# A change to a kernel

A Trainium2 kernel in raw Bass. Each change is traced through the code before it is run; then its result is given, and at the end why.

## The inputs

From the reference program:

~~~python
kernel_name = 'mk_adj_seq_d1_adj_r2_d3fe24'
_drawn_inputs = setup_inputs
def setup_inputs(seed: int=0):
    np.random.seed(seed)
    _w = jnp.asarray
    def _rec_inputs():
        import jax
        import jax.numpy as jnp
        _gk = jax.random.key(seed)
        x = -0.000929 + 1 * jax.random.normal(jax.random.fold_in(_gk, 1), (4096, 128), jnp.float32)
        _a = jax.random.bernoulli(jax.random.fold_in(_gk, 2), 0.00390625, (4096, 4096))
        _a = jnp.logical_or(_a, jnp.swapaxes(_a, -1, -2))
        _a = jnp.logical_or(_a, jnp.eye(4096, dtype=bool))
        adj = _a.astype(jnp.int32)
        return (x, adj)
    x, adj = _rec_inputs()
    def _L0_gnn_setup():
        import jax, jax.numpy as jnp
        import numpy as np
        DIM = 128
        HEADS = 8
        DIM_FF = 512
        N = 2048
        HEAD_DIM = DIM // HEADS
        SCALE = HEAD_DIM ** (-0.5)
        def layer_norm(x, gamma, beta, eps=1e-05):
            mu = jnp.mean(x, axis=-1, keepdims=True)
            var = jnp.var(x, axis=-1, keepdims=True)
            return (x - mu) * jax.lax.rsqrt(var + eps) * gamma + beta
        key = jax.random.key(seed)
        ks = jax.random.split(key, 8)
        x = jax.random.normal(ks[0], (N, DIM), dtype=jnp.float32)
        adj = jax.random.randint(ks[1], (N, N), 0, 2, dtype=jnp.int32)
        adj = adj.at[jnp.arange(N), jnp.arange(N)].set(1)
        s = 1.0 / np.sqrt(DIM)
        w_qkv = jax.random.normal(ks[2], (DIM, 3 * DIM), dtype=jnp.float32) * s
        w_proj = jax.random.normal(ks[3], (DIM, DIM), dtype=jnp.float32) * s
        b_proj = jnp.zeros((DIM,), jnp.float32)
        w1 = jax.random.normal(ks[4], (DIM, DIM_FF), dtype=jnp.float32) * s
        b1 = jnp.zeros((DIM_FF,), jnp.float32)
        w2 = jax.random.normal(ks[5], (DIM_FF, DIM), dtype=jnp.float32) / np.sqrt(DIM_FF)
        b2 = jnp.zeros((DIM,), jnp.float32)
        g1 = jnp.ones((DIM,), jnp.float32)
        be1 = jnp.zeros((DIM,), jnp.float32)
        g2 = jnp.ones((DIM,), jnp.float32)
        be2 = jnp.zeros((DIM,), jnp.float32)
        return {'x': x, 'adj': adj, 'w_qkv': w_qkv, 'w_proj': w_proj, 'b_proj': b_proj, 'w1': w1, 'b1': b1, 'w2': w2, 'b2': b2, 'g1': g1, 'be1': be1, 'g2': g2, 'be2': be2}
    _L0_gnn_all = _L0_gnn_setup()
    _L0_gnn_in = {k: v for k, v in _L0_gnn_all.items() if k in ('w_qkv', 'w_proj', 'b_proj', 'w1', 'b1', 'w2', 'b2', 'g1', 'be1', 'g2', 'be2')}
    del _L0_gnn_all
    return {'x': x, 'adj': adj, 'L0_gnn_w_qkv': _L0_gnn_in['w_qkv'], 'L0_gnn_w_proj': _L0_gnn_in['w_proj'], 'L0_gnn_b_proj': _L0_gnn_in['b_proj'], 'L0_gnn_w1': _L0_gnn_in['w1'], 'L0_gnn_b1': _L0_gnn_in['b1'], 'L0_gnn_w2': _L0_gnn_in['w2'], 'L0_gnn_b2': _L0_gnn_in['b2'], 'L0_gnn_g1': _L0_gnn_in['g1'], 'L0_gnn_be1': _L0_gnn_in['be1'], 'L0_gnn_g2': _L0_gnn_in['g2'], 'L0_gnn_be2': _L0_gnn_in['be2']}
def setup_inputs(seed=0):
    import zlib
    import numpy as np
    out = dict(_drawn_inputs(seed))
    spreads = {'L0_gnn_b_proj': (0.0, 0.1),
     'L0_gnn_b1': (0.0, 0.1),
     'L0_gnn_b2': (0.0, 0.1),
     'L0_gnn_g1': (1.0, 0.2),
     'L0_gnn_be1': (0.0, 0.1),
     'L0_gnn_g2': (1.0, 0.2),
     'L0_gnn_be2': (0.0, 0.1)}
    factors = {}
    for name, (base, spread) in spreads.items():
        noise = np.random.default_rng([zlib.crc32(name.encode()), seed]).standard_normal(out[name].shape)
        drawn = base * np.exp(spread * noise) if base else spread * noise
        out[name] = jnp.asarray(drawn.astype(out[name].dtype))
    for name, factor in factors.items():
        out[name] = (out[name] * factor).astype(out[name].dtype)
    return out
~~~

## The kernel

This version passes the check below. Parts that the changes do not touch are left out, as marked.

~~~python
import numpy as np
import concourse.bass as bass
from concourse import mybir
from contextlib import ExitStack
F32 = mybir.dt.float32
BF16 = mybir.dt.bfloat16
FP8 = mybir.dt.float8e4
I32 = mybir.dt.int32
ALU = mybir.AluOpType
ACT = mybir.ActivationFunctionType
AX = mybir.AxisListType
N, DIM, HEADS, DIM_FF = 4096, 128, 8, 512
HD = DIM // HEADS
SCALE = HD ** -0.5
EPS = 1e-5
BIG = 2.0 ** 100
TILE = 512
TILES = N // TILE
SUB = TILE // 128
SUBS = N // 128
MB = N // 128
CHUNKS = N // 512
Q_PART = [0, 0, 1, 1, 0, 2]
K_PART = [0, 1, 0, 1, 2, 0]
STACK = HD * len(Q_PART)
KROWS = STACK + 3
PAIR = 2
HG = 2
GROUPS = HG * MB
EXPS = GROUPS * 2
ROWS = SUB * HEADS * CHUNKS
LAG = 2
SLOTS = 7
FC = DIM_FF // 128
ROW_START, ROW_END = 4, 59
POOL_MASK = (7, 11, 15, 19, 23)
ROW_LESS = {**{g: 4 for g in range(4, 11)}, **{g: 3 for m in POOL_MASK for g in (m, m + MB)}, 11: 0, 13: 1, 38: 0}
ADJ_W = 1024
ADJ_C = N // ADJ_W
FILL_B = {1 + h: ("q", h) for h in range(HEADS)}
# ... lines 41 to 44 left out
FILL_C = {37: ("sum", 0)}
FILL_D = {10: ("sum", 1), 12: ("proj",), 18: ("h2t",), 20: ("up", 0), 21: ("up", 1), 24: ("up", 2), 25: ("up", 3),
          32: ("down",)}
CONVERT = {}
for _j, _steps in enumerate([(0, 1, 2, 3), (21, 22, 25, 26), (33, 34, 35, 36), (47, 49, 50, 53)]):
    CONVERT.update({g: (_j + 1, f) for f, g in enumerate(_steps)})
SPLIT = {21: 0, 33: 1, 47: 2, 59: 3}
assert len({**FILL_B, **FILL_C, **FILL_D}) == len(FILL_B) + len(FILL_C) + len(FILL_D)
NB, ND = len(FILL_B), len(FILL_C) + len(FILL_D)
SQRT_STEP = 14
GELU_STEP = 28
STORE_STEP = 36
SEEN_STEP = 50
ITEMS = HEADS * (1 + CHUNKS)
FIRST_STEPS = HEADS * (2 + CHUNKS)
FIRST_MASKS = {18 + 3 * n: n for n in range(ADJ_C * SUB)}
FIRST_FILLS = len(FIRST_MASKS) + 2 * SUB
def fills_before(i):
    if isinstance(i, int):
        if i == 0:
            return FIRST_FILLS
        return FIRST_FILLS + NB * min(i, TILES - 1) + len(FILL_C) * i + len(FILL_D) * (i - 1)
    return i * (NB + ND) + (FIRST_FILLS - len(FILL_D))
def fill_plan(b, c, d):
    steps = {**(FILL_B if b else {}), **(FILL_C if c else {}), **(FILL_D if d else {})}
    return {g: (n, steps[g]) for n, g in enumerate(sorted(steps))}
def pool_masked(m):
    return m in POOL_MASK
POOL_PAIRS = {}
# ... lines 74 to 77 left out
NP = len(POOL_PAIRS)
OTHER_PAIRS = {}
# ... lines 80 to 83 left out
NO = len(OTHER_PAIRS)
assert not pool_masked(MB - 1) and not pool_masked(0)
def row_units(g):
    free = [k for k in range(ROW_START, ROW_END) if k not in ROW_LESS]
    spread = ROWS - sum(ROW_LESS.values())
    first = sum(n for k, n in ROW_LESS.items() if k < g) + spread * sum(k < g for k in free) // len(free)
    if g in ROW_LESS:
        return list(range(first, first + ROW_LESS[g]))
    if g not in free:
        return []
    return list(range(first, first + spread * (free.index(g) + 1) // len(free) - spread * free.index(g) // len(free)))
TURNS_OF_6 = next(n for n in range(0, EXPS, 6) if (EXPS - n) % 7 == 0)
PLACE = [n % 6 if n < TURNS_OF_6 else (n - TURNS_OF_6) % 7 for n in range(EXPS)]
def slot(g, q):
    return PLACE[2 * g + q]
def last_user(g, q):
    n = 2 * g + q
    return next(k for k in range(n - 1, n - EXPS, -1) if PLACE[k] == PLACE[n]) // 2
def run_iterations(eng, body, pairs=(TILES - 2) // 2):
    body(0, 0, True, True, False)
    with eng.Fori(0, pairs) as pair:
        body(2 * pair + 1, 1, True, True, True)
        body(2 * pair + 2, 0, True, True, True)
    for i in range(2 * pairs + 1, TILES - 1):
        body(i, i % 2, True, True, True)
    body(TILES - 1, 1, False, True, True)
    body(TILES, 0, False, False, True)
def program(nc, x, adj, w_qkv, w_proj, b_proj, w1, b1, w2, b2, g1, be1, g2, be2, const, out):
    with ExitStack() as ctx:
        def sb(name, shape, dt):
            return ctx.enter_context(nc.sbuf_tensor(name, shape, dt))
        def sem(name):
            return ctx.enter_context(nc.semaphore(name))
        xnT_dram = nc.dram_tensor("xnT_dram", (TILES, DIM, TILE), F32, kind="Internal").ap()
        k_stack = sb("k_stack", [KROWS, HEADS, N], BF16)
        q_stack = [sb(f"q_stack{p}", [KROWS, HEADS, TILE], BF16) for p in range(2)]
# ... lines 120 to 122 left out
        adj_in = sb("adj_in", [128, 2, ADJ_W], I32)
        row_mask = sb("row_mask", [128, 2, N], BF16)
        ident = sb("ident", [128, 128], F32)
        sum_sel = sb("sum_sel", [128, 128], F32)
        part_coef = sb("part_coef", [128, 4], F32)
        ident_bf = sb("ident_bf", [128, 128], BF16)
        neg_ident = sb("neg_ident", [128, 128], BF16)
        wq_rep = sb("wq_rep", [DIM, HEADS, STACK], F32)
# ... lines 131 to 142 left out
        row_max = sb("row_max", [128, SUB, HEADS, CHUNKS], F32)
        neg_max = sb("neg_max", [128, SUB, HEADS], F32)
        max_part = sb("max_part", [128, SUB, HEADS, 3], BF16)
        max_rest = sb("max_rest", [128, SUB, HEADS], F32)
# ... lines 147 to 157 left out
        wk_rep = probs[:, 4, 0:HEADS * STACK].rearrange("p (h r) -> p h r", r=STACK)
        wqkv = probs[:, 5, 0:3 * DIM]
# ... lines 160 to 165 left out
        first_mask = [row_mask[:, 0, :], row_mask[:, 1, :], late_mask[:, 0, :], late_mask[:, 1, :]]
        score_ps = ctx.enter_context(nc.psum_tensor("score_ps", [128, 4, 512], F32))
        row_ps = ctx.enter_context(nc.psum_tensor("row_ps", [128, 2, 512], F32))
        pv_ps = ctx.enter_context(nc.psum_tensor("pv_ps", [128, 512], F32))
        aux_ps = ctx.enter_context(nc.psum_tensor("aux_ps", [128, 512], F32))
        aux_bf = aux_ps[:, :].bitcast(BF16)
        consts_in, x_first, x_in, w_in, wp_in = sem("consts_in"), sem("x_first"), sem("x_in"), sem("w_in"), sem("wp_in")
        wp_clear, set_up, k_ones, w_rep = sem("wp_clear"), sem("set_up"), sem("k_ones"), sem("w_rep")
        ln1_step, xnT_ready, xnT_stored = sem("ln1_step"), sem("xnT_ready"), [sem(f"xnT_stored{p}") for p in range(2)]
        stage_full, v_done = sem("stage_full"), sem("v_done")
        item_full, hi_done, rest_done, mid_done, item_done = (sem("item_full"), sem("hi_done"), sem("rest_done"),
                                                              sem("mid_done"), sem("item_done"))
        scores_bounded, exps_bounded = sem("scores_bounded"), sem("exps_bounded")
        probs_masked, gelu_done, pv_clear = sem("probs_masked"), sem("gelu_done"), sem("pv_clear")
        adj_loaded = [sem(f"adj_loaded{p}") for p in range(2)]
        mask_done, neg_max_done, split_step = sem("mask_done"), sem("neg_max_done"), sem("split_step")
        xq_loaded, q_hi_done, q_mid_done, q_done = sem("xq_loaded"), sem("q_hi_done"), sem("q_mid_done"), sem("q_done")
        row_full, row_done = sem("row_full"), sem("row_done")
        score_full, probs_done, pv_done, attn_ready = (sem("score_full"), sem("probs_done"), sem("pv_done"),
                                                       sem("attn_ready"))
        aux_full, aux_free = sem("aux_full"), sem("aux_free")
# ... lines 187 to 189 left out
        LN_STEPS = 3 * SUB + 2
        LN_STATS = 2 * SUB + 2
        def layer_norm_stats(wait_chain, chain, src):
            for s in range(SUB):
                nc.vector.bn_stats(stats[:, s, :], src[:, s, :]).then_inc(chain, 1)
            wait_chain(SUB)
            settled(nc.vector)
            for s in range(SUB):
                nc.vector.bn_aggr(mean_var[:, s, :], stats[:, s, :]).then_inc(chain, 1)
            wait_chain(2 * SUB)
            nc.vector.tensor_scalar(inv_var[:, :], mean_var[:, :, 1], EPS, None, ALU.add).then_inc(chain, 1)
            wait_chain(2 * SUB + 1)
            nc.vector.reciprocal(inv_var[:, :], inv_var[:, :]).then_inc(chain, 1)
        def layer_norm_apply(chain, src, dst):
            for s in range(SUB):
                nc.vector.tensor_scalar(dst[:, s, :], src[:, s, :], mean_var[:, s, 0:1], rstd[:, s:s + 1],
                                        ALU.subtract, ALU.mult).then_inc(chain, 1)
        def settled(eng):
            eng.sem_inc(passed[eng.engine], 1)
        block = ctx.enter_context(nc.Block())
        @block.sync
        def _(sp):
            x_view = x.rearrange("(t p) d -> p t d", p=128)
            sp.dma_start(x_all[:, 0:SUB, :], x_view[:, 0:SUB, :]).then_inc(x_first, 16)
            sp.dma_start(wqkv, w_qkv).then_inc(w_in, 16)
            sp.dma_start(ident[:, :], const[:, 0:128]).then_inc(consts_in, 16)
            sp.dma_start(sum_sel[:, :], const[:, 128:256]).then_inc(consts_in, 16)
            sp.dma_start(part_coef[:, :], const[:, 256:260]).then_inc(consts_in, 16)
            with nc.allow_non_contiguous_dma(reason="small vectors onto partitions"):
                for n, v in enumerate((g1, be1, g2, be2)):
                    sp.dma_start(gb[:, n:n + 1], v.rearrange("(p a) -> p a", a=1)).then_inc(consts_in, 16)
                sp.dma_start(b1_col[:, :], b1.rearrange("(f p) -> p f", p=128)).then_inc(consts_in, 16)
            sp.dma_start(x_all[:, SUB:, :], x_view[:, SUB:, :]).then_inc(x_in, 16)
            def load_adj(n, c, half):
                sp.dma_start(adj_in[:, half, :], adj[bass.ts(n, 128), c * ADJ_W:(c + 1) * ADJ_W])\
                  .then_inc(adj_loaded[half], 16)
            load_adj(0, 0, 0)
            load_adj(1, 0, 1)
            sp.wait_ge(wp_clear, 1)
            for h in range(HEADS):
                r = 32 * (h % 4)
                sp.dma_start(wp_pad[r:r + HD, h // 4, :], w_proj[h * HD:(h + 1) * HD, :]).then_inc(wp_in, 16)
            sp.dma_start(wp_pad[HD:HD + 1, 0, :], b_proj.rearrange("(a d) -> a d", a=1)).then_inc(wp_in, 16)
            sp.dma_start(w1_sb[:, :], w1).then_inc(wp_in, 16)
            sp.dma_start(w2_sb[:, :, :], w2.rearrange("(f p) d -> p f d", p=128)).then_inc(wp_in, 16)
            sp.dma_start(b2_row[:, :], b2.rearrange("(a d) -> a d", a=1)).then_inc(wp_in, 16)
            for k in range(2, SUB * ADJ_C):
                sp.wait_ge(mask_done, k - 1)
                load_adj(k % SUB, k // SUB, k % 2)
            with sp.Fori(SUB, SUBS) as n:
                for c in range(ADJ_C):
                    sp.wait_ge(mask_done, n * ADJ_C + (c - 1))
                    load_adj(n, c, c % 2)
        @block.gpsimd
        def _(pool):
            nc.gpsimd.memset(wp_pad[:, :, :], 0.0).then_inc(wp_clear, 1)
            nc.gpsimd.memset(ones_row[:, :], 1.0).then_inc(set_up, 1)
            nc.gpsimd.memset(v_ones[:, :, :, HD:HD + 1], 1.0).then_inc(k_ones, 1)
            pool.wait_ge(k_ones, 1)
            two_ones = float(np.array([0x3F803F80], np.uint32).view(np.float32)[0])
            nc.gpsimd.memset(k_stack[STACK:KROWS, :, :].rearrange("r h n -> r (h n)").bitcast(F32),
                             two_ones).then_inc(k_ones, 1)
            pool.wait_ge(k_ones, 2)
            def convert(target, c, half, times):
                pool.wait_ge(adj_loaded[half], 16 * times)
                settled(pool)
                nc.gpsimd.tensor_scalar(target[:, c * ADJ_W:(c + 1) * ADJ_W], adj_in[:, half, :],
                                        0.0, -BIG, ALU.is_equal, ALU.mult).then_inc(mask_done, 1)
            def split_max(n, place):
                pool.wait_ge(neg_max_done, n + 1)
                settled(pool)
                full, rest, part = neg_max[:, place, :], max_rest[:, place, :], max_part[:, place, :, :]
                nc.gpsimd.tensor_copy(part[:, :, 0], full).then_inc(split_step, 1)
                pool.wait_ge(split_step, n * 5 + 1)
                settled(pool)
                nc.gpsimd.tensor_tensor(rest, full, part[:, :, 0], ALU.subtract).then_inc(split_step, 1)
                pool.wait_ge(split_step, n * 5 + 2)
                settled(pool)
                nc.gpsimd.tensor_copy(part[:, :, 1], rest).then_inc(split_step, 1)
                pool.wait_ge(split_step, n * 5 + 3)
                settled(pool)
                nc.gpsimd.tensor_tensor(rest, rest, part[:, :, 1], ALU.subtract).then_inc(split_step, 1)
                pool.wait_ge(split_step, n * 5 + 4)
                settled(pool)
                nc.gpsimd.tensor_copy(part[:, :, 2], rest).then_inc(split_step, 1)
            for n in range(ITEMS):
                blk, h = n // HEADS, n % HEADS
                dst = q_stack[0][0:STACK, h, :] if blk == 0 else k_stack[0:STACK, h, 512 * (blk - 1):512 * blk]
                pool.wait_ge(mid_done, n + 1)
                nc.gpsimd.tensor_tensor(dst, item_rest[n % 2], item_mid[n % 2], ALU.add).then_inc(item_done, 1)
                k = (n - 3) // 3
                if n % 3 == 0 and 0 <= k < SUB * ADJ_C:
                    convert(first_mask[k % SUB], k // SUB, k % 2, k // 2 + 1)
            for j in range(SUB):
                split_max(j, j)
            def mask_probs(i, par, g):
                for q in range(2):
                    pool.wait_ge(exps_bounded, i * NP + (POOL_PAIRS[g, q] + 1))
                    view = probs[:, slot(g, q), :].rearrange("p (a n) -> p a n", a=PAIR)
                    keep = mask_t[par][:, g % MB, :].unsqueeze(1).broadcast_to([128, PAIR, TILE])
                    settled(pool)
                    nc.gpsimd.tensor_tensor(view, view, keep, ALU.mult).then_inc(probs_masked, 1)
            def convert_next(i, j, f):
                if f == 0:
                    pool.wait_ge(neg_max_done, (i + 1) * SUB + (j - 1))
                convert(row_mask[:, j % 2, :], f, f % 2,
                        (i + 1) * (SUB * ADJ_C // 2) + (j * (ADJ_C // 2) + f // 2 + 1))
            def body(i, par, b, c, d):
                for g in range(GROUPS):
                    if c and g >= 1 and pool_masked((g - 1) % MB):
                        mask_probs(i, par, g - 1)
                    if b and g in SPLIT:
                        split_max((i + 1) * SUB + SPLIT[g], SPLIT[g] % 2)
                    if b and g in CONVERT and not (isinstance(i, int) and i == TILES - 2 and CONVERT[g][0] == SUB):
                        convert_next(i, *CONVERT[g])
            for f in range(ADJ_C):
                convert_next(0, 0, f)
            run_iterations(pool, body, (TILES - 4) // 2)
        @block.scalar
        def _(act):
            act.wait_ge(consts_in, 16 * 8)
            act.wait_ge(k_ones, 1)
            def store_mask(dest, f, j):
                src = aux_bf.rearrange("p (a m n) -> p a m n", a=2, m=4)
                dst = dest[:, 8 * f:8 * f + 8, 128 * j:128 * (j + 1)].rearrange("p (a m) n -> p a m n", a=2)
                theirs = [a for a in range(2) if pool_masked(8 * f + 4 * a + 3)]
                assert sum(pool_masked(8 * f + m) for m in range(8)) == len(theirs)
                settled(act)
                if theirs == [0, 1]:
                    nc.scalar.activation(dst[:, :, 0:3, :], src[:, :, 0:3, :], ACT.Copy, scale=-1.0 / BIG,
                                         saturate=False)
                    last = nc.scalar.activation(dst[:, :, 3, :], src[:, :, 3, :], ACT.Copy, scale=1.0 / BIG,
                                                bias=1.0, saturate=False)
                else:
                    ours = 8 - len(theirs)
                    src, dst = aux_bf.rearrange("p (m n) -> p m n", m=8), dest[:, 8 * f:8 * f + 8, 128 * j:128 * (j + 1)]
                    last = nc.scalar.activation(dst[:, 0:ours, :], src[:, 0:ours, :], ACT.Copy, scale=-1.0 / BIG,
                                                saturate=False)
                    if theirs:
                        assert theirs == [1]
                        last = nc.scalar.activation(dst[:, 7, :], src[:, 7, :], ACT.Copy, scale=1.0 / BIG,
                                                    bias=1.0, saturate=False)
                last.then_inc(aux_free, 1)
            def store_shift(dest, half, j):
                nc.scalar.copy(dest[STACK:KROWS, 4 * half:4 * half + 4, 128 * j:128 * (j + 1)],
                               aux_ps[STACK:KROWS, :].rearrange("p (h n) -> p h n", h=4)).then_inc(aux_free, 1)
            def root(c):
                act.wait_ge(ln1_step, c * LN_STEPS + LN_STATS)
                nc.scalar.activation(rstd[:, :], inv_var[:, :], ACT.Sqrt).then_inc(rstd_done, 1)
            def transposed_rows(c):
                act.wait_ge(stage_full, 2 * c + 1)
                if c >= 3:
                    act.wait_ge(xnT_stored[c % 2], 16 * ((c - 1) // 2))
                nc.scalar.activation(xnT[c % 2], pv_ps[:, :], ACT.Identity, scale=gb[:, 0:1],
                                     bias=gb[:, 1:2]).then_inc(xnT_ready, 1)
                if c > 0:
                    act.wait_ge(xnT_ready, c + 1)
                    act.dma_start(xnT_dram[c], xnT[c % 2]).then_inc(xnT_stored[c % 2], 16)
            root(0)
            transposed_rows(0)
            for st in range(FIRST_STEPS):
                c, k = st // HEADS, st % HEADS
                if k == 0 and 1 <= c < CHUNKS:
# ... lines 353 to 374 left out
                if st in FIRST_MASKS:
                    n = FIRST_MASKS[st]
                    act.wait_ge(aux_full, n + 1)
                    store_mask(mask_t[0], n // SUB, n % SUB)
            for n in range(2 * SUB):
                act.wait_ge(aux_full, len(FIRST_MASKS) + n + 1)
                store_shift(q_stack[0], n % 2, n // 2)
            act.wait_ge(xnT_stored[0], 16 * (TILES // 2 - 1))
            act.wait_ge(xnT_stored[1], 16 * (TILES // 2))
            x_view = x.rearrange("(t s p) d -> t p s d", p=128, s=SUB)
            out_view = out.rearrange("(t s p) d -> t p s d", p=128, s=SUB)
            def tile_of(view, t):
                return view[t] if isinstance(t, int) else view[bass.ds(t, 1)].rearrange("a p s d -> p (a s) d")
            def exp_bounded(i, g, q):
                act.wait_ge(scores_bounded, i * NP + (POOL_PAIRS[g, q] + 1))
                nc.scalar.activation(probs[:, slot(g, q), :], probs[:, slot(g, q), :], ACT.Exp,
                                     scale=-1.0).then_inc(exps_bounded, 1)
# ... lines 392 to 459 left out
            act.wait_ge(out_stored, 16 * TILES)
        @block.vector
        def _(dve):
            dve.wait_ge(w_in, 16)
            for r in range(len(Q_PART)):
                nc.vector.tensor_scalar(wq_rep[:, :, HD * r:HD * (r + 1)],
                                        wqkv[:, 0:DIM].rearrange("p (h d) -> p h d", d=HD), SCALE, None,
                                        ALU.mult).then_inc(w_rep, 1)
                nc.vector.tensor_copy(wk_rep[:, :, HD * r:HD * (r + 1)],
                                      wqkv[:, DIM:2 * DIM].rearrange("p (h d) -> p h d", d=HD)).then_inc(w_rep, 1)
            dve.wait_ge(consts_in, 16 * 8)
            nc.vector.tensor_copy(ident_bf[:, :], ident[:, :]).then_inc(w_rep, 1)
            nc.vector.tensor_scalar(neg_ident[:, :], ident[:, :], -BIG, None, ALU.mult).then_inc(w_rep, 1)
            def stats1(c):
                if c == 1:
                    dve.wait_ge(x_in, 16)
                layer_norm_stats(lambda k: dve.wait_ge(ln1_step, c * LN_STEPS + k), ln1_step,
                                 x_all[:, c * SUB:(c + 1) * SUB, :])
            def apply1(c):
                dve.wait_ge(rstd_done, c + 1)
                if c >= 2:
                    dve.wait_ge(stage_full, 2 * (c - 2) + 1)
                layer_norm_apply(ln1_step, x_all[:, c * SUB:(c + 1) * SUB, :], xn_rows[c % 2])
            def row_maximum(total, j, h, ch, mask, slot):
                settled(dve)
                nc.vector.tensor_tensor_reduce(
                    out=masked_out[:, (total - 1) % 2, :], in0=row_ps[:, (total - 1) % 2, :],
                    in1=mask[:, ch * 512:(ch + 1) * 512], scale=1.0, scalar=-3.0e38,
                    op0=ALU.add, op1=ALU.max, accum_out=row_max[:, slot, h, ch:ch + 1]).then_inc(row_done, 1)
            dve.wait_ge(x_first, 16)
            stats1(0)
            apply1(0)
            for st in range(FIRST_STEPS):
                blk, h = st // HEADS, st % HEADS
                if 1 <= st <= ITEMS:
                    n = st - 1
                    dve.wait_ge(hi_done, n + 1)
                    if n >= 2:
                        dve.wait_ge(item_done, n - 1)
                    nc.vector.tensor_tensor(item_rest[n % 2], score_ps[0:STACK, n % 4, :], item_hi[n % 2],
                                            ALU.add).then_inc(rest_done, 1)
                if blk >= 2:
                    ch = blk - 2
                    for j in range(SUB):
                        u = ch * (HEADS * SUB) + h * SUB + j
                        dve.wait_ge(row_full, u + 1)
                        if h == 0:
                            dve.wait_ge(mask_done, ch // 2 * SUB + j + 1)
                        row_maximum(u + 1, j, h, ch, first_mask[j], j)
                if h == 1 and blk + 1 < CHUNKS:
                    stats1(blk + 1)
                if h == 6 and blk + 1 < CHUNKS:
                    apply1(blk + 1)
            dve.wait_ge(v_done, CHUNKS)
            nc.vector.memset(pv_ps[:, :], 0.0).then_inc(pv_clear, 1)
            dve.wait_ge(row_done, ROWS)
            for j in range(SUB):
                nc.vector.tensor_reduce(neg_max[:, j, :], row_max[:, j, :, :], AX.X, ALU.max,
                                        negate=True).then_inc(neg_max_done, 1)
            def maximum(i, u):
                j, h, ch = u // (HEADS * CHUNKS), u // CHUNKS % HEADS, u % CHUNKS
                if h == 0 and ch == 0:
                    dve.wait_ge(neg_max_done, (i + 1) * SUB + (j - 1))
                dve.wait_ge(row_full, (i + 1) * ROWS + (u + 1))
                if h == 0 and ch % 2 == 0:
                    dve.wait_ge(mask_done, (i + 1) * (SUB * ADJ_C) + (j * ADJ_C + ch // 2 + 1))
                row_maximum(u + 1, j, h, ch, row_mask[:, j % 2, :], j % 2)
                if u % (HEADS * CHUNKS) == HEADS * CHUNKS - 1:
                    dve.wait_ge(split_step, (i + 1) * (5 * SUB) + 5 * (j - 1))
                    dve.wait_ge(row_done, (i + 1) * ROWS + (u + 1))
                    nc.vector.tensor_reduce(neg_max[:, j % 2, :], row_max[:, j % 2, :, :], AX.X, ALU.max,
                                            negate=True).then_inc(neg_max_done, 1)
# ... lines 532 to 581 left out
        def _(pe):
            pe.wait_ge(consts_in, 16 * 8)
            pe.wait_ge(w_rep, 2 * len(Q_PART) + 2)
            def transpose_mask(mask, f):
                for m in range(8):
                    last = nc.tensor.transpose(aux_bf[:, 128 * m:128 * (m + 1)],
                                               mask[:, (8 * f + m) * 128:(8 * f + m + 1) * 128], ident_bf[:, :])
                last.then_inc(aux_full, 1)
            def transpose_shift(slot, half):
                for k in range(4):
                    last = nc.tensor.matmul(aux_ps[STACK:KROWS, 128 * k:128 * (k + 1)],
                                            max_part[:, slot, 4 * half + k, :], ident_bf[:, :], start=True, stop=True)
                last.then_inc(aux_full, 1)
            def transpose_rows(c):
                pe.wait_ge(ln1_step, (c + 1) * LN_STEPS)
                pe.wait_ge(v_done, c)
                for s in range(SUB):
                    last = nc.tensor.transpose(pv_ps[:, 128 * s:128 * (s + 1)], xn_rows[c % 2][:, s, :], ident[:, :])
                last.then_inc(stage_full, 1)
            def first_row_scores(ch, h):
                pe.wait_ge(item_done, HEADS * (ch + 1) + h + 1)
                for j in range(SUB):
                    u = ch * (HEADS * SUB) + h * SUB + j
                    if u >= 2:
                        pe.wait_ge(row_done, u - 1)
                    nc.tensor.matmul(row_ps[:, u % 2, :], q_stack[0][0:STACK, h, 128 * j:128 * (j + 1)],
                                     k_stack[0:STACK, h, ch * 512:(ch + 1) * 512], start=True, stop=True)\
                      .then_inc(row_full, 1)
            transpose_rows(0)
            for st in range(FIRST_STEPS):
# ... lines 612 to 614 left out
                if st < ITEMS:
# ... lines 616 to 618 left out
                        pe.wait_ge(rest_done, st - 3)
                    nc.tensor.matmul(score_ps[0:STACK, st % 4, :], (wq_rep if blk == 0 else wk_rep)[:, h, :],
                                     xnT[chunk % 2], start=True, stop=True).then_inc(item_full, 1)
                if blk >= 2:
                    first_row_scores(blk - 2, h)
                if h == 4 and blk < CHUNKS:
                    pe.wait_ge(xnT_ready, blk + 1)
                    for s in range(SUB):
                        last = nc.tensor.matmul(pv_ps[:, 128 * s:128 * (s + 1)],
# ... lines 628 to 630 left out
                if st in FIRST_MASKS:
                    n = FIRST_MASKS[st]
                    if n > 0:
                        pe.wait_ge(aux_free, n)
                    pe.wait_ge(mask_done, n + 1)
                    transpose_mask(first_mask[n % SUB], n // SUB)
            for n in range(2 * SUB):
                pe.wait_ge(aux_free, len(FIRST_MASKS) + n)
                pe.wait_ge(split_step, 5 * (n // 2 + 1))
                transpose_shift(n // 2, n % 2)
            pe.wait_ge(k_ones, 2)
            pe.wait_ge(v_done, TILES)
            pe.wait_ge(pv_clear, 1)
            pe.wait_ge(wp_in, 16 * (3 + HEADS + 1))
            pe.wait_ge(set_up, 1)
            def row_scores(i, nxt, u):
                j, h, ch = u // (HEADS * CHUNKS), u // CHUNKS % HEADS, u % CHUNKS
                if j == 0 and ch == 0:
                    pe.wait_ge(q_done, i * HEADS + (h + 1))
                pe.wait_ge(row_done, (i + 1) * ROWS + (u - 1))
                nc.tensor.matmul(row_ps[:, u % 2, :], q_stack[nxt][0:STACK, h, 128 * j:128 * (j + 1)],
                                 k_stack[0:STACK, h, ch * 512:(ch + 1) * 512], start=True, stop=True)\
                  .then_inc(row_full, 1)
# ... lines 654 to 692 left out
            def fill(i, nxt, base, pos, what):
# ... lines 694 to 701 left out
                    return transpose_mask(row_mask[:, j % 2, :], f)
                elif what[0] == "shift":
                    _, j, half = what
                    pe.wait_ge(split_step, (i + 1) * (5 * SUB) + 5 * (j + 1))
                    return transpose_shift(j % 2, half)
                elif what[0] == "sum":
                    pe.wait_ge(attn_ready, i * HG + (1 if what[1] == 0 else 0))
                    last = nc.tensor.matmul(aux_ps[:, :], sum_sel[:, :], attn[:, what[1], :], start=True, stop=True)
                elif what[0] == "proj":
# ... lines 711 to 740 left out
                    def row_run(a, b):
                        for u in rows[a:b]:
                            row_scores(i, nxt, u)
# ... lines 744 to 759 left out
def constants():
    c = np.zeros((128, 260), np.float32)
    c[:, 0:128] = np.eye(128)
    for col in range(128):
        c[32 * (col // 32) + HD, 128 + col] = 1.0
    for r in range(STACK):
        c[r, 256] = -1.0 if Q_PART[r // HD] >= 1 else 0.0
        c[r, 257] = -1.0 if Q_PART[r // HD] == 2 else 0.0
        c[r, 258] = -1.0 if K_PART[r // HD] >= 1 else 0.0
        c[r, 259] = -1.0 if K_PART[r // HD] == 2 else 0.0
    return c
def kernel(**inputs):
# ... lines 772 to 778 left out
    args = [nc.dram_tensor(n, a.shape, mybir.dt.from_np(a.dtype), kind="ExternalInput").ap()
            for n, a in arrays.items()]
    out = nc.dram_tensor("out", (N, DIM), F32, kind="ExternalOutput").ap()
# ... lines 782 to 785 left out
~~~

## The check

Each version is built for the chip and then run in the instruction-level simulator with its race detector on. The run must end, and the outputs must be finite and agree with the reference within bounds. A version can fail by a data race, a semaphore race, a deadlock, NaN or inf, wrong values, a read of memory that it has not written, or a refusal by the build. The simulator fills memory that was never written with NaN and refuses most reads of bytes that still belong to an earlier tile. The race detector takes semaphore waits and drains, with what follows from them, as order. Queue order serves between TensorE's matmuls and transposes, except in the row-tile case below; on another engine it does not order a compute instruction's write after an earlier compute instruction's read, whatever the distance. It also counts as data races, when nothing orders them, two engines on one PSUM bank and 32-partition quadrant, reads included; two matmuls from different row tiles of one tiling mode into one bank and quadrant; and two Pool instructions in which different Q7 cores both read or both write the same 16 partitions, the cores being counted from each operand's start partition. A wait on an engine's compute instruction covers its earlier compute instructions. Most reads of SBUF or PSUM bytes last written under another tensor's name are refused, padding included.

## Change 1, to the kernel above

~~~diff
--- before.py
+++ after.py
@@ -29,6 +29,7 @@
 GROUPS = HG * MB
 EXPS = GROUPS * 2
 ROWS = SUB * HEADS * CHUNKS
+SPLIT_OPS = 5
 LAG = 2
 SLOTS = 7
 FC = DIM_FF // 128
@@ -56,9 +57,17 @@
 STORE_STEP = 36
 SEEN_STEP = 50
 ITEMS = HEADS * (1 + CHUNKS)
-FIRST_STEPS = HEADS * (2 + CHUNKS)
-FIRST_MASKS = {18 + 3 * n: n for n in range(ADJ_C * SUB)}
-FIRST_FILLS = len(FIRST_MASKS) + 2 * SUB
+ROW_LAG = 4
+FIRST_STEPS = ITEMS + ROW_LAG
+FIRST_FILLS = ADJ_C * SUB
+FIRST_MASKS = {18 + 3 * n: n for n in range(FIRST_FILLS)}
+DVE_MASKS = {3: 2, 5: 3}
+POOL_FIRST_MASKS = {10 + 4 * k: 4 + k for k in range(FIRST_FILLS - 4)}
+POOL_NEXT_MASKS = {60: 0, 64: 1, 68: 2}
+POOL_ONES = {11 + 8 * h: h for h in range(HEADS)}
+def first_rows(st):
+    n = st - ROW_LAG
+    return (n % HEADS, n // HEADS - 1) if n >= HEADS else (None, None)
 def fills_before(i):
     if isinstance(i, int):
         if i == 0:
@@ -175,6 +184,7 @@
         stage_full, v_done = sem("stage_full"), sem("v_done")
         item_full, hi_done, rest_done, mid_done, item_done = (sem("item_full"), sem("hi_done"), sem("rest_done"),
                                                               sem("mid_done"), sem("item_done"))
+        shift_full, shift_stored = sem("shift_full"), sem("shift_stored")
         scores_bounded, exps_bounded = sem("scores_bounded"), sem("exps_bounded")
         probs_masked, gelu_done, pv_clear = sem("probs_masked"), sem("gelu_done"), sem("pv_clear")
         adj_loaded = [sem(f"adj_loaded{p}") for p in range(2)]
@@ -209,8 +219,12 @@
         block = ctx.enter_context(nc.Block())
         @block.sync
         def _(sp):
+            def load_adj(n, c, half):
+                sp.dma_start(adj_in[:, half, :], adj[bass.ts(n, 128), c * ADJ_W:(c + 1) * ADJ_W])\
+                  .then_inc(adj_loaded[half], 16)
             x_view = x.rearrange("(t p) d -> p t d", p=128)
             sp.dma_start(x_all[:, 0:SUB, :], x_view[:, 0:SUB, :]).then_inc(x_first, 16)
+            load_adj(0, 0, 0)
             sp.dma_start(wqkv, w_qkv).then_inc(w_in, 16)
             sp.dma_start(ident[:, :], const[:, 0:128]).then_inc(consts_in, 16)
             sp.dma_start(sum_sel[:, :], const[:, 128:256]).then_inc(consts_in, 16)
@@ -220,11 +234,10 @@
                     sp.dma_start(gb[:, n:n + 1], v.rearrange("(p a) -> p a", a=1)).then_inc(consts_in, 16)
                 sp.dma_start(b1_col[:, :], b1.rearrange("(f p) -> p f", p=128)).then_inc(consts_in, 16)
             sp.dma_start(x_all[:, SUB:, :], x_view[:, SUB:, :]).then_inc(x_in, 16)
-            def load_adj(n, c, half):
-                sp.dma_start(adj_in[:, half, :], adj[bass.ts(n, 128), c * ADJ_W:(c + 1) * ADJ_W])\
-                  .then_inc(adj_loaded[half], 16)
-            load_adj(0, 0, 0)
             load_adj(1, 0, 1)
+            for k in range(2, 4):
+                sp.wait_ge(mask_done, k - 1)
+                load_adj(k % SUB, k // SUB, k % 2)
             sp.wait_ge(wp_clear, 1)
             for h in range(HEADS):
                 r = 32 * (h % 4)
@@ -233,7 +246,7 @@
             sp.dma_start(w1_sb[:, :], w1).then_inc(wp_in, 16)
             sp.dma_start(w2_sb[:, :, :], w2.rearrange("(f p) d -> p f d", p=128)).then_inc(wp_in, 16)
             sp.dma_start(b2_row[:, :], b2.rearrange("(a d) -> a d", a=1)).then_inc(wp_in, 16)
-            for k in range(2, SUB * ADJ_C):
+            for k in range(4, SUB * ADJ_C):
                 sp.wait_ge(mask_done, k - 1)
                 load_adj(k % SUB, k // SUB, k % 2)
             with sp.Fori(SUB, SUBS) as n:
@@ -245,43 +258,54 @@
             nc.gpsimd.memset(wp_pad[:, :, :], 0.0).then_inc(wp_clear, 1)
             nc.gpsimd.memset(ones_row[:, :], 1.0).then_inc(set_up, 1)
             nc.gpsimd.memset(v_ones[:, :, :, HD:HD + 1], 1.0).then_inc(k_ones, 1)
-            pool.wait_ge(k_ones, 1)
             two_ones = float(np.array([0x3F803F80], np.uint32).view(np.float32)[0])
-            nc.gpsimd.memset(k_stack[STACK:KROWS, :, :].rearrange("r h n -> r (h n)").bitcast(F32),
-                             two_ones).then_inc(k_ones, 1)
-            pool.wait_ge(k_ones, 2)
             def convert(target, c, half, times):
                 pool.wait_ge(adj_loaded[half], 16 * times)
                 settled(pool)
                 nc.gpsimd.tensor_scalar(target[:, c * ADJ_W:(c + 1) * ADJ_W], adj_in[:, half, :],
                                         0.0, -BIG, ALU.is_equal, ALU.mult).then_inc(mask_done, 1)
+            def split(full, rest, part, start):
+                nc.gpsimd.tensor_copy(part[0], full).then_inc(split_step, 1)
+                pool.wait_ge(split_step, start + 1)
+                settled(pool)
+                nc.gpsimd.tensor_tensor(rest, full, part[0], ALU.subtract).then_inc(split_step, 1)
+                pool.wait_ge(split_step, start + 2)
+                settled(pool)
+                nc.gpsimd.tensor_copy(part[1], rest).then_inc(split_step, 1)
+                pool.wait_ge(split_step, start + 3)
+                settled(pool)
+                nc.gpsimd.tensor_tensor(rest, rest, part[1], ALU.subtract).then_inc(split_step, 1)
+                pool.wait_ge(split_step, start + 4)
+                settled(pool)
+                nc.gpsimd.tensor_copy(part[2], rest).then_inc(split_step, 1)
+            def split_first():
+                pool.wait_ge(neg_max_done, SUB)
+                split(neg_max[:, :, :], max_rest[:, :, :], [max_part[:, :, :, k] for k in range(3)], 0)
             def split_max(n, place):
                 pool.wait_ge(neg_max_done, n + 1)
                 settled(pool)
-                full, rest, part = neg_max[:, place, :], max_rest[:, place, :], max_part[:, place, :, :]
-                nc.gpsimd.tensor_copy(part[:, :, 0], full).then_inc(split_step, 1)
-                pool.wait_ge(split_step, n * 5 + 1)
-                settled(pool)
-                nc.gpsimd.tensor_tensor(rest, full, part[:, :, 0], ALU.subtract).then_inc(split_step, 1)
-                pool.wait_ge(split_step, n * 5 + 2)
-                settled(pool)
-                nc.gpsimd.tensor_copy(part[:, :, 1], rest).then_inc(split_step, 1)
-                pool.wait_ge(split_step, n * 5 + 3)
-                settled(pool)
-                nc.gpsimd.tensor_tensor(rest, rest, part[:, :, 1], ALU.subtract).then_inc(split_step, 1)
-                pool.wait_ge(split_step, n * 5 + 4)
-                settled(pool)
-                nc.gpsimd.tensor_copy(part[:, :, 2], rest).then_inc(split_step, 1)
+                split(neg_max[:, place, :], max_rest[:, place, :], [max_part[:, place, :, k] for k in range(3)],
+                      n * SPLIT_OPS - (SUB - 1) * SPLIT_OPS)
             for n in range(ITEMS):
                 blk, h = n // HEADS, n % HEADS
                 dst = q_stack[0][0:STACK, h, :] if blk == 0 else k_stack[0:STACK, h, 512 * (blk - 1):512 * blk]
                 pool.wait_ge(mid_done, n + 1)
                 nc.gpsimd.tensor_tensor(dst, item_rest[n % 2], item_mid[n % 2], ALU.add).then_inc(item_done, 1)
-                k = (n - 3) // 3
-                if n % 3 == 0 and 0 <= k < SUB * ADJ_C:
+                if n in POOL_FIRST_MASKS:
+                    k = POOL_FIRST_MASKS[n]
+                    if k == 4:
+                        pool.wait_ge(mask_done, 4)
                     convert(first_mask[k % SUB], k // SUB, k % 2, k // 2 + 1)
-            for j in range(SUB):
-                split_max(j, j)
+                if n in POOL_NEXT_MASKS:
+                    f = POOL_NEXT_MASKS[n]
+                    pool.wait_ge(row_done, (2 * f + 2) * HEADS * SUB)
+                    convert(row_mask[:, 0, :], f, f % 2, SUB * ADJ_C // 2 + f // 2 + 1)
+                if n in POOL_ONES:
+                    pool.wait_ge(item_done, n + 1)
+                    nc.gpsimd.memset(k_stack[STACK:KROWS, POOL_ONES[n], :].bitcast(F32), two_ones).then_inc(k_ones, 1)
+                    pool.wait_ge(k_ones, 2 + POOL_ONES[n])
+            split_first()
+            convert(row_mask[:, 0, :], ADJ_C - 1, (ADJ_C - 1) % 2, SUB * ADJ_C // 2 + (ADJ_C - 1) // 2 + 1)
             def mask_probs(i, par, g):
                 for q in range(2):
                     pool.wait_ge(exps_bounded, i * NP + (POOL_PAIRS[g, q] + 1))
@@ -302,13 +326,9 @@
                         split_max((i + 1) * SUB + SPLIT[g], SPLIT[g] % 2)
                     if b and g in CONVERT and not (isinstance(i, int) and i == TILES - 2 and CONVERT[g][0] == SUB):
                         convert_next(i, *CONVERT[g])
-            for f in range(ADJ_C):
-                convert_next(0, 0, f)
             run_iterations(pool, body, (TILES - 4) // 2)
         @block.scalar
         def _(act):
-            act.wait_ge(consts_in, 16 * 8)
-            act.wait_ge(k_ones, 1)
             def store_mask(dest, f, j):
                 src = aux_bf.rearrange("p (a m n) -> p a m n", a=2, m=4)
                 dst = dest[:, 8 * f:8 * f + 8, 128 * j:128 * (j + 1)].rearrange("p (a m) n -> p a m n", a=2)
@@ -346,6 +366,8 @@
                     act.wait_ge(xnT_ready, c + 1)
                     act.dma_start(xnT_dram[c], xnT[c % 2]).then_inc(xnT_stored[c % 2], 16)
             root(0)
+            act.wait_ge(consts_in, 16 * 8)
+            act.wait_ge(k_ones, 1)
             transposed_rows(0)
             for st in range(FIRST_STEPS):
                 c, k = st // HEADS, st % HEADS
@@ -376,9 +398,12 @@
                     n = FIRST_MASKS[st]
                     act.wait_ge(aux_full, n + 1)
                     store_mask(mask_t[0], n // SUB, n % SUB)
-            for n in range(2 * SUB):
-                act.wait_ge(aux_full, len(FIRST_MASKS) + n + 1)
-                store_shift(q_stack[0], n % 2, n // 2)
+            for j in range(SUB):
+                act.wait_ge(shift_full, j + 1)
+                nc.scalar.copy(q_stack[0][STACK:KROWS, :, 128 * j:128 * (j + 1)],
+                               score_ps[STACK:KROWS, 2 * (j % 2):2 * (j % 2) + 2, :]
+                               .rearrange("p b n -> p (b n)").rearrange("p (h n) -> p h n", h=HEADS))\
+                  .then_inc(shift_stored, 1)
             act.wait_ge(xnT_stored[0], 16 * (TILES // 2 - 1))
             act.wait_ge(xnT_stored[1], 16 * (TILES // 2))
             x_view = x.rearrange("(t s p) d -> t p s d", p=128, s=SUB)
@@ -460,16 +485,6 @@
             act.wait_ge(out_stored, 16 * TILES)
         @block.vector
         def _(dve):
-            dve.wait_ge(w_in, 16)
-            for r in range(len(Q_PART)):
-                nc.vector.tensor_scalar(wq_rep[:, :, HD * r:HD * (r + 1)],
-                                        wqkv[:, 0:DIM].rearrange("p (h d) -> p h d", d=HD), SCALE, None,
-                                        ALU.mult).then_inc(w_rep, 1)
-                nc.vector.tensor_copy(wk_rep[:, :, HD * r:HD * (r + 1)],
-                                      wqkv[:, DIM:2 * DIM].rearrange("p (h d) -> p h d", d=HD)).then_inc(w_rep, 1)
-            dve.wait_ge(consts_in, 16 * 8)
-            nc.vector.tensor_copy(ident_bf[:, :], ident[:, :]).then_inc(w_rep, 1)
-            nc.vector.tensor_scalar(neg_ident[:, :], ident[:, :], -BIG, None, ALU.mult).then_inc(w_rep, 1)
             def stats1(c):
                 if c == 1:
                     dve.wait_ge(x_in, 16)
@@ -486,9 +501,25 @@
                     out=masked_out[:, (total - 1) % 2, :], in0=row_ps[:, (total - 1) % 2, :],
                     in1=mask[:, ch * 512:(ch + 1) * 512], scale=1.0, scalar=-3.0e38,
                     op0=ALU.add, op1=ALU.max, accum_out=row_max[:, slot, h, ch:ch + 1]).then_inc(row_done, 1)
+            def first_masks(k):
+                dve.wait_ge(adj_loaded[k % 2], 16 * (k // 2 + 1))
+                nc.vector.tensor_scalar(first_mask[k % SUB][:, 0:ADJ_W], adj_in[:, k % 2, :],
+                                        0.0, -BIG, ALU.is_equal, ALU.mult).then_inc(mask_done, 1)
             dve.wait_ge(x_first, 16)
             stats1(0)
+            first_masks(0)
             apply1(0)
+            dve.wait_ge(w_in, 16)
+            for r in range(len(Q_PART)):
+                nc.vector.tensor_scalar(wq_rep[:, :, HD * r:HD * (r + 1)],
+                                        wqkv[:, 0:DIM].rearrange("p (h d) -> p h d", d=HD), SCALE, None,
+                                        ALU.mult).then_inc(w_rep, 1)
+                nc.vector.tensor_copy(wk_rep[:, :, HD * r:HD * (r + 1)],
+                                      wqkv[:, DIM:2 * DIM].rearrange("p (h d) -> p h d", d=HD)).then_inc(w_rep, 1)
+            dve.wait_ge(consts_in, 16 * 8)
+            nc.vector.tensor_copy(ident_bf[:, :], ident[:, :]).then_inc(w_rep, 1)
+            nc.vector.tensor_scalar(neg_ident[:, :], ident[:, :], -BIG, None, ALU.mult).then_inc(w_rep, 1)
+            first_masks(1)
             for st in range(FIRST_STEPS):
                 blk, h = st // HEADS, st % HEADS
                 if 1 <= st <= ITEMS:
@@ -498,14 +529,16 @@
                         dve.wait_ge(item_done, n - 1)
                     nc.vector.tensor_tensor(item_rest[n % 2], score_ps[0:STACK, n % 4, :], item_hi[n % 2],
                                             ALU.add).then_inc(rest_done, 1)
-                if blk >= 2:
-                    ch = blk - 2
+                if st in DVE_MASKS:
+                    first_masks(DVE_MASKS[st])
+                rh, ch = first_rows(st)
+                if rh is not None:
                     for j in range(SUB):
-                        u = ch * (HEADS * SUB) + h * SUB + j
+                        u = ch * (HEADS * SUB) + rh * SUB + j
                         dve.wait_ge(row_full, u + 1)
-                        if h == 0:
+                        if rh == 0:
                             dve.wait_ge(mask_done, ch // 2 * SUB + j + 1)
-                        row_maximum(u + 1, j, h, ch, first_mask[j], j)
+                        row_maximum(u + 1, j, rh, ch, first_mask[j], j)
                 if h == 1 and blk + 1 < CHUNKS:
                     stats1(blk + 1)
                 if h == 6 and blk + 1 < CHUNKS:
@@ -513,9 +546,8 @@
             dve.wait_ge(v_done, CHUNKS)
             nc.vector.memset(pv_ps[:, :], 0.0).then_inc(pv_clear, 1)
             dve.wait_ge(row_done, ROWS)
-            for j in range(SUB):
-                nc.vector.tensor_reduce(neg_max[:, j, :], row_max[:, j, :, :], AX.X, ALU.max,
-                                        negate=True).then_inc(neg_max_done, 1)
+            nc.vector.tensor_reduce(neg_max[:, :, :], row_max[:, :, :, :], AX.X, ALU.max,
+                                    negate=True).then_inc(neg_max_done, SUB)
             def maximum(i, u):
                 j, h, ch = u // (HEADS * CHUNKS), u // CHUNKS % HEADS, u % CHUNKS
                 if h == 0 and ch == 0:
@@ -525,7 +557,7 @@
                     dve.wait_ge(mask_done, (i + 1) * (SUB * ADJ_C) + (j * ADJ_C + ch // 2 + 1))
                 row_maximum(u + 1, j, h, ch, row_mask[:, j % 2, :], j % 2)
                 if u % (HEADS * CHUNKS) == HEADS * CHUNKS - 1:
-                    dve.wait_ge(split_step, (i + 1) * (5 * SUB) + 5 * (j - 1))
+                    dve.wait_ge(split_step, SPLIT_OPS * (1 + i * SUB + (j - 1)))
                     dve.wait_ge(row_done, (i + 1) * ROWS + (u + 1))
                     nc.vector.tensor_reduce(neg_max[:, j % 2, :], row_max[:, j % 2, :, :], AX.X, ALU.max,
                                             negate=True).then_inc(neg_max_done, 1)
@@ -587,18 +619,18 @@
                     last = nc.tensor.transpose(aux_bf[:, 128 * m:128 * (m + 1)],
                                                mask[:, (8 * f + m) * 128:(8 * f + m + 1) * 128], ident_bf[:, :])
                 last.then_inc(aux_full, 1)
-            def transpose_shift(slot, half):
+            def transpose_shift(bank, slot, half):
                 for k in range(4):
-                    last = nc.tensor.matmul(aux_ps[STACK:KROWS, 128 * k:128 * (k + 1)],
+                    last = nc.tensor.matmul(bank[STACK:KROWS, 128 * k:128 * (k + 1)],
                                             max_part[:, slot, 4 * half + k, :], ident_bf[:, :], start=True, stop=True)
-                last.then_inc(aux_full, 1)
+                return last
             def transpose_rows(c):
                 pe.wait_ge(ln1_step, (c + 1) * LN_STEPS)
                 pe.wait_ge(v_done, c)
                 for s in range(SUB):
                     last = nc.tensor.transpose(pv_ps[:, 128 * s:128 * (s + 1)], xn_rows[c % 2][:, s, :], ident[:, :])
                 last.then_inc(stage_full, 1)
-            def first_row_scores(ch, h):
+            def first_row_scores(h, ch):
                 pe.wait_ge(item_done, HEADS * (ch + 1) + h + 1)
                 for j in range(SUB):
                     u = ch * (HEADS * SUB) + h * SUB + j
@@ -619,8 +651,8 @@
                         pe.wait_ge(rest_done, st - 3)
                     nc.tensor.matmul(score_ps[0:STACK, st % 4, :], (wq_rep if blk == 0 else wk_rep)[:, h, :],
                                      xnT[chunk % 2], start=True, stop=True).then_inc(item_full, 1)
-                if blk >= 2:
-                    first_row_scores(blk - 2, h)
+                if first_rows(st)[0] is not None:
+                    first_row_scores(*first_rows(st))
                 if h == 4 and blk < CHUNKS:
                     pe.wait_ge(xnT_ready, blk + 1)
                     for s in range(SUB):
@@ -634,11 +666,15 @@
                         pe.wait_ge(aux_free, n)
                     pe.wait_ge(mask_done, n + 1)
                     transpose_mask(first_mask[n % SUB], n // SUB)
-            for n in range(2 * SUB):
-                pe.wait_ge(aux_free, len(FIRST_MASKS) + n)
-                pe.wait_ge(split_step, 5 * (n // 2 + 1))
-                transpose_shift(n // 2, n % 2)
-            pe.wait_ge(k_ones, 2)
+            pe.wait_ge(split_step, SPLIT_OPS)
+            for j in range(SUB):
+                if j >= 2:
+                    pe.wait_ge(shift_stored, j - 1)
+                for half in range(2):
+                    last = transpose_shift(score_ps[:, 2 * (j % 2) + half, :], j, half)
+                last.then_inc(shift_full, 1)
+            pe.wait_ge(shift_stored, SUB)
+            pe.wait_ge(k_ones, 1 + HEADS)
             pe.wait_ge(v_done, TILES)
             pe.wait_ge(pv_clear, 1)
             pe.wait_ge(wp_in, 16 * (3 + HEADS + 1))
@@ -702,8 +738,8 @@
                     return transpose_mask(row_mask[:, j % 2, :], f)
                 elif what[0] == "shift":
                     _, j, half = what
-                    pe.wait_ge(split_step, (i + 1) * (5 * SUB) + 5 * (j + 1))
-                    return transpose_shift(j % 2, half)
+                    pe.wait_ge(split_step, SPLIT_OPS * (1 + i * SUB + (j + 1)))
+                    last = transpose_shift(aux_ps[:, :], j % 2, half)
                 elif what[0] == "sum":
                     pe.wait_ge(attn_ready, i * HG + (1 if what[1] == 0 else 0))
                     last = nc.tensor.matmul(aux_ps[:, :], sum_sel[:, :], attn[:, what[1], :], start=True, stop=True)
~~~

### Trace

1. Hunks in order.
 - Constants: SPLIT_OPS=5, ROW_LAG=4, FIRST_STEPS 80→76, FIRST_FILLS 24→16, and mask tables that divide the first masks between DVE and Pool.
 - Semaphores: shift_full and shift_stored are new.
 - SP: adj loads are reordered.
 - Pool: one big ones memset becomes eight; the four first splits become split_first; masks 0..3 leave Pool; three of the four next-tile masks move into the item loop.
 - ACT: the consts_in and k_ones waits move after root(0); shifts are copied from score_ps.
 - DVE: weight replication moves after apply1(0); first_masks is added; rows lag 4 steps; one reduce increments neg_max_done by 4.
 - PE: row lag, shifts into score_ps, a k_ones target of 9, new split_step targets.

2. Row schedule. first_rows(12) has n=8, giving (0,0); first_rows(43) has n=39, giving (7,3); first_rows(75) has n=71, giving (7,7). u=ch*32+rh*4+j therefore runs 0..255 without gaps, and PE and DVE use the same function. Item index 8*(ch+1)+h equals n, so `pe.wait_ge(item_done, HEADS * (ch + 1) + h + 1)` at step st waits for item st-4.

3. Does the shorter lag deadlock? DVE emits the rest of item st-4 at step st-3, before that step's rows, and PE's own item matmul waits `rest_done, st - 3`, the same item. Pool then needs mid_done, whose lines on ACT are partly left out. Nothing printed makes that item depend on PE's step st. No cycle shows.

4. mask_done now has two incrementing engines. Can a wait be met by the wrong one? DVE gives 1..4 in order (before apply1(0), after w_rep, at steps 3 and 5). Pool's first increment follows `if k == 4: pool.wait_ge(mask_done, 4)`. All DVE increments precede Pool's, so each value has one meaning.

5. Mask loads. SP load k=2 waits mask_done 1, so half 0 is free; k=3 waits 2; k=4 waits 3. DVE waits 16*(k//2+1) on the half. first_masks(1) needs w_in, consts_in and load 1, all issued before SP's first mask wait. Loads 2 and 3 precede wp_clear, which Pool gives at once. No cycle. int32 in and bf16 out on DVE tensor_scalar is ordinary SBUF traffic. DVE rows wait on mask_done `ch // 2 * SUB + j + 1`, so the engine's own mask write is covered too. What late_mask overlays is left out.

6. Pool masks: k=7 comes at n=22, needed by rows at step 28; k=11 at n=38 for step 44; k=15 at n=54 for step 60. PE transposes mask 4 at step 30 and mask 15 at step 63. All come earlier than their use.

7. Next-tile masks overwrite first_mask[0], which is row_mask[:,0]. For f=0 at n=60, Pool waits row_done 64, meaning chunks 0 and 1, exactly columns 0..1023. For f=2 at n=68 it waits 192, reached at step 59, whose row matmuls need item 55. PE's transposes of this mask sit at steps 18, 30, 42 and 54, ahead of item matmuls 60, 64 and 68, whose chain ends in Pool's mid_done wait. f=3 follows split_first, which waits for all rows. SP's loads for n=4 wait 15, 16, 17, 18 and Pool's counts reach them in turn; adj_loaded targets are 9 and 10 times 16.

8. Ones memsets start at partition 96, so Q7 cores are counted from there, while a convert writes those partitions with another core. Is each memset fenced? Before it stands `pool.wait_ge(item_done, n + 1)`, covering item n and earlier converts (n even, ones at odd n). After it stands `pool.wait_ge(k_ones, 2 + POOL_ONES[n])`: values 2..9. PE waits 1+HEADS=9. The slice is 4096 contiguous bf16, 2048 fp32 words. Fenced.

9. Splits. split_first gives 5. For (i,j), n=4(i+1)+j, start=5n-15=5(1+4i+j). PE's shift waits 5(1+4i+j+1), the end of that split. DVE's reduce for j waits 5(1+4i+j-1), the end of split j-2, which used the same slot.

10. At i=0, j=0 that DVE wait is 0, where the old code waited 15. Can the reduce overwrite neg_max[:,0] while split_first reads it? It also follows row_full above ROWS, given by PE's row_scores, and PE passed `pe.wait_ge(split_step, SPLIT_OPS)` before those. The value 5 comes from the last split op and covers the earlier ones. Closed, and the same path orders max_rest and max_part.

11. The merged reduce: in [128,4,8,8], out [128,4,8], axis X. It waits row_done 256. Its `.then_inc(neg_max_done, SUB)` jumps 0 to 4; split_first waits 4, DVE's first main row waits 3 (the jump covers its row_max overwrite), and convert_next for j=1 waits 4. The Trainium skill's overview says compute semaphores increment by 1; whether the builder takes 4 on a compute instruction is not shown by the printed lines. The arithmetic is right, and this stays a residual doubt.

12. Shifts in score_ps. PE writes partitions 96..98, the fourth quadrant; items used 0..95. j=0 uses banks 0 and 1, j=1 banks 2 and 3, and j=2 waits shift_stored 1, j=3 waits 2. So ACT and PE never share a bank and quadrant. The PSUM page's rule that `first_mm` clears bits, not data, leaves earlier columns readable. Flattening two banks gives 1024 columns as 8 heads of 128, matching 4*half+k. PE waits shift_stored 4 before scores reuse the banks or q_stack[0]'s shift rows are read.

13. aux counts: 16 mask fills now, and fills_before(0)=16; the symbolic form uses FIRST_FILLS too. The main "shift" branch now sets `last` like "sum"; the common tail that increments aux_full is left out. root(0) moves before consts_in but reads only inv_var, behind ln1_step 10; gb's wait still precedes transposed_rows(0).

14. Weighing: no printed line leaves an unordered access, a missing count or a cycle. The riskiest new access is the first main reduce over neg_max with a zero split_step target, closed by PE's `pe.wait_ge(split_step, SPLIT_OPS)`. The increment of 4 and the left-out lines are what remains. The forecast is a pass.

Verdict before the run: it passes the check (chance of passing: 77 in 100).

### Result

The version passed the check.

## Why change 1 passed

A near version failed with a data race:

~~~text
RaceCondition: Serialization hazard (Pool instruction with Q7 core 6 writing SBUF partitions 96-111 then Pool instruction with Q7 core 0 writing SBUF partitions 96-111): the earlier instruction is Pool instruction #88 and engine Pool is only synchronized with Pool instructions through #87 when the current instruction issues; two Q7 cores both reading, or both writing, the same 16 SBUF partitions at the same time can corrupt data and hang the Pool engine (seen on trn2 hardware). Make the Pool engine wait for the earlier instruction's completion before it issues the current one.
Earlier instruction:
[cut]
~~~

From that version to this one:

~~~diff
--- before.py
+++ after.py
@@ -65,5 +65,5 @@
 POOL_FIRST_MASKS = {10 + 4 * k: 4 + k for k in range(FIRST_FILLS - 4)}
 POOL_NEXT_MASKS = {60: 0, 64: 1, 68: 2}
-POOL_ONES = {12 + 8 * h: h for h in range(HEADS)}
+POOL_ONES = {11 + 8 * h: h for h in range(HEADS)}
 def first_rows(st):
     n = st - ROW_LAG
~~~

The place where this could most easily have broken is the new memset of ones in Pool's item loop. `k_stack[STACK:KROWS, POOL_ONES[n], :]` starts at partition 96, so Q7 core 0 writes there, while `convert` writes a full-height mask whose partitions 96-111 belong to core 6. The check counts two cores writing those 16 partitions as a race unless a wait or an explicit drain orders them.

The fence is `pool.wait_ge(item_done, n + 1)`. It covers item n's add and everything Pool issued earlier, but not a `convert` issued after that add in the same trip. `POOL_ONES = {11 + 8 * h: h for h in range(HEADS)}` gives odd trips 11 to 67. The converts sit at 10 to 54 in steps of 4 and at 60, 64 and 68, all even. Every earlier convert therefore precedes the awaited add, and `pool.wait_ge(k_ones, 2 + POOL_ONES[n])` fences what follows.

The near version's `12 + 8 * h` reaches 60 and 68, which `POOL_NEXT_MASKS` also holds. The convert then falls between add and memset: core 6 against core 0 on partitions 96-111, synchronized only through the instruction before. The pair is likely the one at trip 60. The rule comes from the check's text and the message.

The trace in hindsight. Step 8 decided it: it counted the cores from the start partition, asked for a wait on both sides of each memset, and noted that the ones trips are odd and the convert trips even, which is exactly what the near version lost.

Step 14 ranked the first main reduce over `neg_max` as riskiest; the near run instead shows the memset's placement to be the fragile point.

The pass settles step 11's doubt for this build and simulator: `.then_inc(neg_max_done, SUB)`, an increment of 4, is accepted; on a chip, not run. Step 3 (ACT's `mid_done` lines), step 5 (what `late_mask` overlays) and step 13 (the tail that increments `aux_full`) rested partly on left-out lines.

To carry over. When a Pool instruction starting at a non-zero partition is placed in a loop with full-height Pool work, list the trips of each and check that the awaited instruction is the last Pool instruction in which another core touches the same 16 partitions in the same way, or is issued after it.
